# A change to a kernel

A Trainium2 kernel in raw Bass. Each change is traced through the code before it is run; then its result is given, and at the end why.

## The inputs

From the reference program:

~~~python
kernel_name = 'mk_sandwich_d1_jaxref_r8_37dac5'
~~~

The reference program's inputs, by name, type and shape:

~~~text
L0_attn_x: float32 [2, 1024, 128]
L0_attn_gamma_in: float32 [128]
L0_attn_Wq: float32 [128, 1024]
L0_attn_Wk: float32 [128, 1024]
L0_attn_Wv: float32 [128, 1024]
L0_attn_gnn_w: float32 [2, 64, 64]
L0_attn_gnn_b: float32 [2, 64]
L0_attn_lin_w: float32 [64, 64]
L0_attn_lin_b: float32 [64]
L0_attn_Wo: float32 [1024, 128]
L0_attn_gamma_out: float32 [128]
L0_ffn_wqkv: float32 [2, 128, 1536]
L0_ffn_q_scale: float32 [2, 64]
L0_ffn_k_scale: float32 [2, 64]
L0_ffn_wo: float32 [2, 512, 128]
L0_ffn_ln_g: float32 [2, 128]
L0_ffn_ln_b: float32 [2, 128]
L0_ffn_w1: float32 [2, 128, 682]
L0_ffn_b1: float32 [2, 682]
L0_ffn_w2: float32 [2, 341, 128]
L0_ffn_b2: float32 [2, 128]
~~~

## The kernel

This version passes the check below. Parts that the changes do not touch are left out, as marked.

~~~python
from contextlib import ExitStack
import numpy as np
import concourse.bass as bass
from concourse import mybir
F32 = mybir.dt.float32
F32R = mybir.dt.float32r
BF16 = mybir.dt.bfloat16
ACT = mybir.ActivationFunctionType
ALU = mybir.AluOpType
AX = mybir.AxisListType
P = 128
NB, NT, DM = 2, 1024, 128
NBLK = NT // P
HA, DH = 16, 64
HB = 8
INNER = HB * DH
HID = 341
DEPTH = 2
EPS = 1e-5
BIG = float(2.0 ** 100)
class Eng:
    def __init__(self, sem):
        self.sem, self.n, self.ops, self.seen = sem, 0, [], {}
    def need(self, *marks):
        for m in marks:
            if m is not None and self.seen.get(id(m[0]), 0) < m[1]:
                self.seen[id(m[0])] = m[1]
                self.ops.append((m[0], m[1]))
    def do(self, fn, sig=True):
        if sig:
            self.n += 1
        self.ops.append((fn, sig))
        return (self.sem, self.n) if sig else None
    def dma(self, fn, sem, count):
        self.ops.append((fn, sem, count))
    def emit(self, eng):
        for op in self.ops:
            if len(op) == 3:
                op[0](eng).then_inc(op[1], 16)
            elif callable(op[0]):
                ins = op[0](eng)
                if op[1]:
                    ins.then_inc(self.sem, 1)
            else:
                eng.wait_ge(op[0], op[1])
def program(nc, I, OUT):
    with ExitStack() as ctx:
# ... lines 48 to 52 left out
        def ar(n):
            return sb([P, n])[:, :]
        def sem(name):
            return ctx.enter_context(nc.semaphore(name))
        pe, dve, act, pool, sp = (Eng(sem("s_" + n)) for n in ("pe", "dve", "act", "pool", "sp"))
        PS = ctx.enter_context(nc.psum_tensor("PS", [P, 8 * 512], F32))
        bank_free = [[] for _ in range(8)]
        def bank(k, n=1):
            return PS[:, k * 512:(k + n) * 512]
        def own(k, n=1):
            for b in range(k, k + n):
                pe.need(*bank_free[b])
        def free(k, *marks):
            bank_free[k] = list(marks)
        nload = [0]
        def load(dst, src, after=()):
            s = sem(f"ld{nload[0]}")
            nload[0] += 1
            sp.need(*after)
            sp.dma(lambda e: e.dma_start(dst, src), s, 16)
            return (s, 16)
        x0 = sb([P, 16, DM])
        x_tiles = I["L0_attn_x"].rearrange("b (k p) d -> p (b k) d", p=P)
        m_x = load(x0[:], x_tiles)
        identF = sb([P, P])
# ... lines 78 to 83 left out
        identB = sb([P, P], BF16)
        half = sb([P, 16])
# ... lines 86 to 123 left out
        def layernorm(dst, src, m_src, ks=range(16), gam=None, m_gam=None, bet=None):
            ks = list(ks)
            a, z = ks[0], ks[-1] + 1
            for k in ks:
                dve.need(m_src(k))
                m = dve.do(lambda e, k=k: e.bn_stats(st6[:, k, :], src[:, k, :]))
            dve.need(m)
            for k in ks:
                m = dve.do(lambda e, k=k: e.bn_aggr(mv[:, k, :], st6[:, k, :]))
            dve.need(m)
            m = dve.do(lambda e: e.tensor_scalar(rs[:, a:z], mv[:, a:z, 1], EPS, None, ALU.add))
            pool.need(m, m_half)
            m = pool.do(lambda e: e.tensor_tensor(rs[:, a:z], rs[:, a:z], half[:, a:z], ALU.pow))
            dve.need(m, m_gam)
            out = {}
            for k in ks:
                out[k] = dve.do(lambda e, k=k: e.tensor_scalar(dst[:, k, :], src[:, k, :], mv[:, k, 0:1], rs[:, k:k + 1],
                                                               ALU.subtract, ALU.mult))
            for t, op in ((gam, ALU.mult), (bet, ALU.add)):
                if t is not None:
                    dve.need(out[ks[-1]])
                    m = dve.do(lambda e, t=t, op=op: e.tensor_tensor(dst[:, a:z, :], dst[:, a:z, :],
                                                                    t[:].unsqueeze(1).broadcast_to([P, z - a, DM]), op))
                    out = {k: m for k in ks}
            return out
# ... lines 149 to 216 left out
        VL = [sb([P, 8, 66], F32R) for _ in range(R3)]
# ... lines 218 to 264 left out
        S = [dict() for _ in range(NH)]
# ... lines 266 to 269 left out
        def proj(t):
# ... lines 271 to 276 left out
            for i, (which, T1) in enumerate((("k", K1[r]), ("q", Q1[r]))):
                sc = 0.125 if which == "q" else 1.0
                for c in range(2):
                    bk = 6 + c
# ... lines 281 to 287 left out
                    mh = act.do(lambda e, T1=T1, sl=sl, bk=bk, sc=sc: e.activation(T1[:, sl], bank(bk), ACT.Copy, scale=sc))
# ... lines 289 to 301 left out
            for c in range(2):
                bk = 6 + c
# ... lines 304 to 308 left out
                pv = bank(bk).rearrange("p (k d) -> p k d", k=4)
                ks = slice(4 * c, 4 * c + 4)
                act.need(mm, old(t - R3, "n6"), old(t - R3, "av"))
                a1 = act.do(lambda e, pv=pv, ks=ks: e.copy(vF[r][:, ks, :], pv[:, :, 0:DH]))
                a2 = act.do(lambda e, pv=pv, ks=ks: e.copy(vW[r][:, ks, :], pv[:, :, DH:P]))
                a3 = act.do(lambda e, pv=pv, ks=ks: e.copy(VH[r][:, ks, 0:DH], pv[:, :, 0:DH]))
                dve.need(a3)
                d1 = dve.do(lambda e, pv=pv, ks=ks: e.tensor_tensor(VL[r][:, ks, 0:DH], pv[:, :, 0:DH],
                                                                    f32(VH[r][:, ks, 0:DH]), ALU.subtract))
                free(bk, a3, d1)
                s["va"], s["vl"] = a3, d1
            pool.need(a1, *m_gb)
            s["vb"] = pool.do(lambda e: e.tensor_tensor(vB[r][:, :, :], vF[r][:, :, :],
                                                        gb[:, 0:1, :].broadcast_to([P, 8, DH]), ALU.add))
        def smax(t):
            r, s = t % R3, S[t]
            pe.need(s["ql"], s["kl"], s["q2"], m_cmB)
            for ib in range(8):
                w = (ib + 1) * P
                b0 = 0 if ib >= 4 else ib % 2
                nb = 2 if ib >= 4 else 1
                own(b0, nb)
                for c in range(nb):
                    lo, hi = c * 512, min(w, (c + 1) * 512)
                    pe.do(lambda e, b0=b0, c=c, lo=lo, hi=hi, ib=ib, last=(hi == w): e.matmul(
                        bank(b0 + c)[:, 0:hi - lo], Q1[r][:, ib * P:(ib + 1) * P], K1[r][:, lo:hi],
                        start=True, stop=not last), False)
                d0 = (ib * P) % 512
                mm = pe.do(lambda e, bb=b0 + nb - 1, d0=d0: e.matmul(bank(bb)[:, d0:d0 + P], identB[:], cmB[:, 0, :],
                                                                     start=False, stop=True))
                dve.need(mm, old(t - 2, "mrow_pe"))
                md = dve.do(lambda e, b0=b0, nb=nb, w=w, ib=ib: e.tensor_reduce(
                    nm[t % 2][:, ib:ib + 1], bank(b0, nb)[:, 0:w], AX.X, ALU.max, negate=True))
                for k in range(nb):
                    free(b0 + k, md)
# ... lines 344 to 348 left out
        def mrow(t):
            r, s = t % R3, S[t]
            pe.need(s["nm"], m_idR)
            for c in range(2):
                own(6 + c)
# ... lines 354 to 357 left out
                s["q2m"] = act.do(lambda e, c=c: e.copy(Q2[r][64:66, c * 512:(c + 1) * 512], bank(6 + c)[64:66, :]))
                free(6 + c, s["q2m"])
# ... lines 360 to 362 left out
        def scores(t, fill):
# ... lines 364 to 367 left out
            def av(k):
                c, jb, i0, n, o = tiles[k]
                if jb == 0:
                    own(4)
                pe.need(ready[k])
                dst = bank(4)[0:66, i0 - c * 512:512]
                pe.do(lambda e: e.matmul(dst, VH[r][:, jb, :], Eh[:, o:o + n], start=(jb == 0), stop=False), False)
                pe.do(lambda e: e.matmul(dst, VL[r][:, jb, :], Eh[:, o:o + n], start=False, stop=False), False)
                mm = pe.do(lambda e: e.matmul(dst, VH[r][:, jb, :], El[:, o:o + n], start=False, stop=(jb == 4 * c + 3)))
                if jb == 4 * c + 3:
                    act.need(mm, old(t - 1, "g0"))
                    s["rt"] = act.do(lambda e: e.copy(RT[:, c * 512:(c + 1) * 512], bank(4)[0:66, :]))
                    free(4, s["rt"])
                s["av"] = mm
            for k, (c, jb, i0, n, o) in enumerate(tiles):
                bk = 2 + k % 2
                own(bk)
                diag = jb >= 4 * c
                mm = pe.do(lambda e, bk=bk, jb=jb, i0=i0, n=n: e.matmul(bank(bk)[:, 0:n], K1[r][:, jb * P:(jb + 1) * P],
                                                                        Q1[r][:, i0:i0 + n], start=True, stop=False), False)
                mm = pe.do(lambda e, bk=bk, jb=jb, i0=i0, n=n, d=diag: e.matmul(
                    bank(bk)[:, 0:n], K2[r][:, jb * P:(jb + 1) * P], Q2[r][:, i0:i0 + n], start=False, stop=not d), not diag)
                if diag:
                    mm = pe.do(lambda e, bk=bk: e.matmul(bank(bk)[:, 0:P], identB[:], cmB[:, 1, :], start=False, stop=True))
# ... lines 392 to 394 left out
                me = act.do(lambda e, bk=bk, n=n, q=q: e.activation(Es[:, q, 0:n], bank(bk)[:, 0:n], ACT.Exp))
                free(bk, me)
                dve.need(me, old(t - 1, "l2"))
                mh = dve.do(lambda e, n=n, q=q, o=o: e.tensor_copy(Eh[:, o:o + n], Es[:, q, 0:n]))
                if diag:
                    dve.need(old(t - 2, "gz"), s.get("e") or old(t - 1, "e"))
                    s["e"] = dve.do(lambda e, q=q, jb=jb: e.scalar_tensor_tensor(
                        dscr[:, 0:P], Es[:, q, 0:P], 1.0, identF[:], ALU.mult, ALU.mult, accum_out=eD[u][:, jb:jb + 1]))
                dve.need(mh)
# ... lines 404 to 406 left out
                if k >= LAG:
                    av(k - LAG)
            fill()
            for k in range(len(tiles) - LAG, len(tiles)):
                av(k)
        def bc(ap):
            return ap.unsqueeze(2).broadcast_to([P, 8, DH])
        def graph1(t):
            r, u, s = t % R3, t % 2, S[t]
            pe.need(s["rt"], *m_wg)
            own(4)
            for k in range(8):
                mz = pe.do(lambda e, k=k: e.matmul(bank(4)[:, k:k + 1], RT[64:66, k * P:(k + 1) * P], identF[64:66, 64:65],
                                                   start=True, stop=True), k == 7)
            gm = []
            for c in range(2):
                own(6 + c)
# ... lines 424 to 427 left out
                gm.append(mm)
# ... lines 429 to 432 left out
            free(4, a)
# ... lines 434 to 436 left out
            b_ = dve.do(lambda e: e.tensor_tensor(g[:, 3, :], g[:, 0, :], g[:, 1, :], ALU.add))
            c_ = dve.do(lambda e: e.reciprocal(g[:, 2, :], g[:, 0, :]))
            dve.need(b_)
            d_ = dve.do(lambda e: e.reciprocal(g[:, 3, :], g[:, 3, :]))
            s["gz"] = d_
            pool.need(a, s["va"], old(t - 1, "n3"))
            n2 = pool.do(lambda e: e.tensor_tensor(t1, vW[r], bc(g[:, 1, :]), ALU.mult))
            dve.need(n2, d_, c_, *gm)
            dve.need(old(t - 2, "ofT"))
            for c in range(2):
                ks = slice(4 * c, 4 * c + 4)
                pv = bank(6 + c).rearrange("p (k d) -> p k d", k=4)
                n1 = dve.do(lambda e, ks=ks, pv=pv: e.tensor_tensor(OF[t % 2][:, ks, 0:DH], pv[:, :, 0:DH],
                                                                    bc(g[:, 2, :])[:, ks, :], ALU.mult))
                n3 = dve.do(lambda e, ks=ks, pv=pv: e.tensor_tensor(t1[:, ks, :], t1[:, ks, :], pv[:, :, DH:P], ALU.add))
                free(6 + c, n3)
            s["o1"] = n1
            dve.need(n3)
            n4 = dve.do(lambda e: e.tensor_tensor(t1, t1, bc(g[:, 3, :]), ALU.mult))
            dve.need(n4, s["vb"], old(t - 1, "ge1"))
            n6 = dve.do(lambda e: e.tensor_tensor(t2, t1, vB[r], ALU.add))
            s["n3"] = s["n6"] = n6
            act.need(n6, old(t - 2, "fuse"))
            s["ge1"] = act.do(lambda e: e.activation(fF[u], t2, ACT.Gelu))
            act.need(s["ge1"], old(t - 1, "l2"))
            a = act.do(lambda e: e.copy(F2[:, :, 0:DH], fF[u]))
            pool.need(s["ge1"], old(t - 1, "gl"))
            p = pool.do(lambda e: e.tensor_tensor(gf, fF[u], bc(g[:, 1, :]), ALU.mult))
            dve.need(a, old(t - 1, "l2"))
            d1 = dve.do(lambda e: e.tensor_tensor(F2[:, :, DH:P], fF[u], f32(F2[:, :, 0:DH]), ALU.subtract))
            act.need(p)
            a2 = act.do(lambda e: e.copy(G2[:, :, 0:DH], gf))
            dve.need(a2, p)
            s["gl"] = dve.do(lambda e: e.tensor_tensor(G2[:, :, DH:P], gf, f32(G2[:, :, 0:DH]), ALU.subtract))
            s["f2"] = [a, d1, a2, s["gl"]]
        def graph2(t):
            u, s = t % 2, S[t]
            pe.need(*s["f2"])
            for c in range(2):
                own(5)
                for (cc, jb, i0, n, o) in tiles:
                    if cc != c:
                        continue
                    dst = bank(5)[:, i0 - c * 512:512]
                    pe.do(lambda e, d=dst, jb=jb, n=n, o=o: e.matmul(d, F2[:, jb, :], Eh[:, o:o + n],
                                                                     start=(jb == 0), stop=False), False)
                    pe.do(lambda e, d=dst, jb=jb, n=n, o=o: e.matmul(d, F2[:, jb, :], El[:, o:o + n],
# ... lines 484 to 488 left out
                s["rt2"] = act.do(lambda e, c=c: e.copy(RT2[:, c * 512:(c + 1) * 512], bank(5)))
                free(5, s["rt2"])
            s["l2"] = mm
        def graph2b(t):
            u, s = t % 2, S[t]
            own(5)
# ... lines 495 to 500 left out
            fb = pool.do(lambda e: e.tensor_tensor(fB, fF[u], gb[:, 1:2, :].broadcast_to([P, 8, DH]), ALU.add))
            s["fuse"] = fb
            dve.need(mm, fb)
            p1 = dve.do(lambda e: e.tensor_tensor(t3, bank(5).rearrange("p (k d) -> p k d", k=8), bc(gZ[u][:, 3, :]), ALU.mult))
            free(5, p1)
            s["p1"] = p1
            dve.need(p1, old(t - 1, "ge2"))
            s["p2"] = dve.do(lambda e: e.tensor_tensor(t4, t3, fB, ALU.add))
            act.need(s["p2"], s["o1"])
            s["ge2"] = act.do(lambda e: e.activation(OF[t % 2][:, :, DH:P], t4, ACT.Gelu))
        def tail(t):
# ... lines 512 to 514 left out
            for c in range(2):
                own(6 + c)
                for k in range(4):
                    mm = pe.do(lambda e, c=c, k=k: e.transpose(bank(6 + c)[:, k * P:(k + 1) * P], OF[t % 2][:, 4 * c + k, :],
                                                               identF[:]), k == 3)
                act.need(mm, old(t - 1, "y"))
                a = act.do(lambda e, c=c: e.copy(OFT[:, c * 512:(c + 1) * 512], bank(6 + c)))
                free(6 + c, a)
            s["ofT"] = mm
            pe.need(a)
            for c in range(2):
                own(6 + c)
                for k in range(4):
                    mm = pe.do(lambda e, c=c, k=k: e.matmul(bank(6 + c)[:, k * P:(k + 1) * P],
                                                            OFT[:, (4 * c + k) * P:(4 * c + k + 1) * P], WO[:, h, :],
                                                            start=True, stop=True), k == 3)
                dve.need(mm, m_Y if t == 0 else S[t - 1]["yd"])
                ks = slice(8 * b + 4 * c, 8 * b + 4 * c + 4)
                d = dve.do(lambda e, c=c, ks=ks: e.tensor_tensor(Y[:, ks, :], Y[:, ks, :],
                                                                 bank(6 + c).rearrange("p (k d) -> p k d", k=4), ALU.add))
                free(6 + c, d)
            s["y"], s["yd"] = mm, d
        t3 = ar(512).rearrange("p (k d) -> p k d", k=8)
        t4 = ar(512).rearrange("p (k d) -> p k d", k=8)
        proj(0)
        smax(0)
        mrow(0)
        for t in range(NH + 2):
            if t + 1 < NH:
                proj(t + 1)
                smax(t + 1)
            if 0 <= t - 1 < NH:
                graph2(t - 1)
            def fill():
                if 0 <= t - 1 < NH:
                    graph2b(t - 1)
                if t + 1 < NH:
                    mrow(t + 1)
            if t < NH:
                scores(t, fill)
            else:
                fill()
            if 0 <= t - 2 < NH:
                tail(t - 2)
            if t < NH:
                graph1(t)
        m_y = S[NH - 1]["yd"]
        m = layernorm(Y, Y, lambda k: m_y, gam=gam_out, m_gam=m_gout)
        mm_ = m[15]
        m = layernorm(Y, Y, lambda k: mm_)
        dve.need(m[15])
        m_x1 = dve.do(lambda e: e.tensor_tensor(x0[:], x0[:], Y, ALU.add))
        own(7)
        fence = (pe.do(lambda e: e.transpose(bank(7)[:, 0:P], identF[:], identF[:])), m_x1,
                 act.do(lambda e: e.copy(fsc[:, 0:1], identF[:, 0:1])), pool.do(lambda e: e.memset(fsc[:, 1:2], 0.0)))
        free(7, fence[0])
        for q in (pe, dve, act, pool, sp):
            q.need(*fence)
        first.close()
        scope[0] = ctx
        X = ar(2048).rearrange("p (k d) -> p k d", k=16)
        ffn(nc, I, ctx, locals())
        block = ctx.enter_context(nc.Block())
        block.sync(lambda e: sp.emit(e))
        block.tensor(lambda e: pe.emit(e))
        block.vector(lambda e: dve.emit(e))
        block.scalar(lambda e: act.emit(e))
        block.gpsimd(lambda e: pool.emit(e))
def ffn(nc, I, ctx, g):
    pe, dve, act, pool, sp = (g[n] for n in ("pe", "dve", "act", "pool", "sp"))
# ... lines 585 to 870 stand in the diff
    causal[0] = np.where(i[None, :] <= i[:, None], 0.0, -BIG)
    causal[1] = causal[0].T
    j = np.arange(2 * P) - P
    diff = i[:, None] - j[None, :]
    band = np.where((diff >= 0) & (diff <= 64), 0.0, -BIG).astype(np.float32)
    f = np.float32
    hidx = np.arange(0, DH, 2, dtype=f)
    inv = (f(1.0) / np.power(f(10000.0), hidx / f(DH))).astype(f)
    t = np.arange(NT, dtype=f)
    fr = (t[:, None] * inv[None, :]).astype(f)
    fr = np.concatenate([fr, fr], -1).astype(np.float64)
    base = ((hidx + f(0.4 * DH)) / f(1.4 * DH)).astype(f)
    power = ((t - NT // 2) / f(32.0)).astype(f)
    sc = base[None, :].astype(np.float64) ** power[:, None].astype(np.float64)
# ... lines 885 to 891 stand in the diff
    from concourse.bass_utils import run_bass_kernel_spmd
    nc = bacc.Bacc("TRN2", target_bir_lowering=False, num_devices=1)
    arrays = {k: np.ascontiguousarray(v) for k, v in inputs.items()}
    arrays.update(constants())
    I = {k: nc.dram_tensor("in_" + k, a.shape, mybir.dt.from_np(a.dtype), kind="ExternalInput").ap() for k, a in arrays.items()}
    out = nc.dram_tensor("out_0", (NB, NT, DM), F32, kind="ExternalOutput").ap()
    program(nc, I, out)
    r = run_bass_kernel_spmd(nc, [{"in_" + k: a for k, a in arrays.items()}], core_ids=[0])
    return r.results[0]["out_0"]
~~~

## The check

Each version is built for the chip and then run in the instruction-level simulator with its race detector on. The run must end, and the outputs must be finite and agree with the reference within bounds. A version can fail by a data race, a semaphore race, a deadlock, NaN or inf, wrong values, a read of memory that it has not written, or a refusal by the build. The simulator fills memory that was never written with NaN and refuses most reads of bytes that still belong to an earlier tile.

## Change 1, to the kernel above

~~~diff
--- before.py
+++ after.py
@@ -585,286 +585,366 @@
     X, x0, ar, load, bank, own, free, sb, layernorm = (g[n] for n in (
         "X", "x0", "ar", "load", "bank", "own", "free", "sb", "layernorm"))
     identF, identB, sem, half, fence, OUT = (g[n] for n in ("identF", "identB", "sem", "half", "fence", "OUT"))
-    F = list(fence)
+    W3 = 192
     wqkv = ar(1536)
     wo = ar(512).rearrange("p (c n) -> p c n", c=4)
     w1 = ar(2 * HID)
     w2 = ar(384).rearrange("p (c n) -> p c n", c=3)
-    tab = ar(4 * 512).rearrange("p (s k d) -> p s k d", s=4, k=8)
-    tabl = ar(4 * 512).rearrange("p (s k d) -> p s k d", s=4, k=8)
-    qks = ar(4 * DH).rearrange("p (s d) -> p s d", s=4)
-    lgb = ar(3 * DM).rearrange("p (s d) -> p s d", s=3)
+    tab = ar(4 * 512).rearrange("p (f k s d) -> p f k s d", f=2, k=8, s=2)
+    tabl = ar(4 * 512).rearrange("p (f k s d) -> p f k s d", f=2, k=8, s=2)
+    qks = ar(4 * DH).rearrange("p (f s d) -> p f s d", f=2, s=2)
+    lnp = ar(2)
+    b2 = ar(DM)
     b1 = ar(2 * HID)
     H = ar(2048).rearrange("p (k d) -> p k d", k=16)
     HT = ar(2048)
-    qk = [ar(1024) for _ in range(2)]
-    qr = ar(1024)
+    qr = [ar(1024) for _ in range(2)]
     tm = ar(1024)
     sq = ar(1024)
-    ss = [ar(16) for _ in range(2)]
+    ss = [ar(16) for _ in range(3)]
     KT = ar(4 * 1024).rearrange("p (c n) -> p c n", c=4)
-    QT = ar(512).rearrange("p (c n) -> p c n", c=4)
+    QT = [ar(512).rearrange("p (c n) -> p c n", c=4) for _ in range(2)]
     V = ar(8 * 512).rearrange("p (k n) -> p k n", k=8)
-    E = ar(8 * 256).rearrange("p (h n) -> p h n", h=8)
+    VP = ar(8 * 512).rearrange("p (k n) -> p k n", k=8)
+    E = ar(8 * W3).rearrange("p (h n) -> p h n", h=8)
     ET = ar(8 * 256).rearrange("p (h n) -> p h n", h=8)
-    nmx = ar(8)
-    Z = ar(8)
-    rZ = ar(8)
+    nmx = [ar(8) for _ in range(2)]
+    sc8 = [ar(8) for _ in range(2)]
+    Z = [ar(8) for _ in range(2)]
+    rZ = [ar(8) for _ in range(2)]
     O = ar(512)
     OT = ar(512)
-    A = ar(HID)
-    G = ar(HID)
-    PT = ar(384).rearrange("p (c n) -> p c n", c=3)
+    A = [ar(HID) for _ in range(2)]
+    G = [ar(HID) for _ in range(2)]
+    PT = [ar(384).rearrange("p (c n) -> p c n", c=3) for _ in range(2)]
     bandF = ar(256)
     band = sb([P, 256], BF16)
     m_band = load(bandF, I["c_band"])
     dve.need(m_band)
     m_bandB = dve.do(lambda e: e.tensor_copy(band[:], bandF))
-    m_tab = load(tab, I["c_rot"].rearrange("s (k p) d -> p s k d", p=P))
+    m_tab = [load(tab[:, f], I["c_rot"][f].rearrange("(k p) s d -> p k s d", p=P)) for f in range(2)]
     m_h0 = dve.do(lambda e: e.memset(H[:, :, :], 0.0))
     m = layernorm(X, x0, lambda k: None)
-    m_X = m[15]
-    m_res = None
-    last_h = m_h0
-    rel = F
-    s_sh = sem("shift")
-    nsh = [0]
-    def shifted(m_src, m_free):
+    m_X = {k: m[15] for k in range(16)}
+    rel = list(fence)
+    s_shift = [sem("shift0"), sem("shift1")]
+    nsh = [0, 0]
+    def shifted(b, m_src, m_free):
         sp.need(m_src, *m_free)
-        for b in range(NB):
-            k0 = 8 * b
-            sp.dma(lambda e, k0=k0: e.dma_start(H[1:P, k0:k0 + 8, 64:128], X[0:P - 1, k0:k0 + 8, 64:128]), s_sh, 16)
-            sp.dma(lambda e, k0=k0: e.dma_start(H[0:1, k0 + 1:k0 + 8, 64:128], X[P - 1:P, k0:k0 + 7, 64:128]), s_sh, 16)
-            nsh[0] += 2
-        dve.need(m_src, *m_free)
-        d = dve.do(lambda e: e.tensor_copy(H[:, :, 0:64], X[:, :, 0:64]))
-        return [d, (s_sh, 16 * nsh[0])]
-    def transposed(m_src, m_free):
-        pe.need(*m_src)
+        k0, s_sh = 8 * b, s_shift[b]
+        sp.dma(lambda e: e.dma_start(H[1:P, k0:k0 + 8, 64:128], X[0:P - 1, k0:k0 + 8, 64:128]), s_sh, 16)
+        sp.dma(lambda e: e.dma_start(H[0:1, k0 + 1:k0 + 8, 64:128], X[P - 1:P, k0:k0 + 7, 64:128]), s_sh, 16)
+        nsh[b] += 2
+        pool.need(m_src, *m_free)
+        d = pool.do(lambda e: e.tensor_copy(H[:, k0:k0 + 8, 0:64], X[:, k0:k0 + 8, 0:64]))
+        return [d, (s_sh, 16 * nsh[b])]
+    def transposed(m_src, m_free, affine):
+        out = {}
         for q in range(4):
+            pe.need(*m_src[q // 2])
             own(q)
             for r in range(4):
                 t = pe.do(lambda e, q=q, r=r: e.transpose(bank(q)[:, r * P:(r + 1) * P], H[:, 4 * q + r, :], identF[:]), r == 3)
             act.need(t, *m_free)
-            a = act.do(lambda e, q=q: e.copy(HT[:, q * 512:(q + 1) * 512], bank(q)))
+            if affine:
+                a = act.do(lambda e, q=q: e.activation(HT[:, q * 512:(q + 1) * 512], bank(q), ACT.Identity,
+                                                       bias=lnp[:, 1:2], scale=lnp[:, 0:1]))
+            else:
+                a = act.do(lambda e, q=q: e.copy(HT[:, q * 512:(q + 1) * 512], bank(q)))
             free(q, a)
-        return t, a
-    hfree = [m_h0]
+            out.update({4 * q + r: a for r in range(4)})
+        return t, out
+    zero_rows = [m_h0, m_h0]
+    t_h = None
     htfree = []
+    last = {}
     for l in range(DEPTH):
         m_w = [load(wqkv, I["L0_ffn_wqkv"][l], after=rel), load(wo, I["L0_ffn_wo"][l].rearrange("(c p) n -> p c n", p=P)),
-               load(w1, I["L0_ffn_w1"][l]),
-               load(w2[:, 0:2, :], I["L0_ffn_w2"][l][0:256, :].rearrange("(c p) n -> p c n", p=P)),
-               load(w2[0:85, 2, :], I["L0_ffn_w2"][l][256:HID, :]),
-               load(lgb[:, 0, :], I["L0_ffn_ln_g"][l:l + 1, :].broadcast_to([P, DM])),
-               load(lgb[:, 1, :], I["L0_ffn_ln_b"][l:l + 1, :].broadcast_to([P, DM])),
-               load(lgb[:, 2, :], I["L0_ffn_b2"][l:l + 1, :].broadcast_to([P, DM])),
+               load(b2, I["L0_ffn_b2"][l:l + 1, :].broadcast_to([P, DM])),
                load(b1, I["L0_ffn_b1"][l:l + 1, :].broadcast_to([P, 2 * HID]))]
+        m_w2 = [load(w1, I["L0_ffn_w1"][l]),
+                load(w2[:, 0:2, :], I["L0_ffn_w2"][l][0:256, :].rearrange("(c p) n -> p c n", p=P)),
+                load(w2[0:85, 2, :], I["L0_ffn_w2"][l][256:HID, :]),
+                load(lnp[:, 0:1], I["L0_ffn_ln_g"][l].rearrange("(d a) -> d a", a=1)),
+                load(lnp[:, 1:2], I["L0_ffn_ln_b"][l].rearrange("(d a) -> d a", a=1))]
+        m_s = []
         for s, name in enumerate(("L0_ffn_q_scale", "L0_ffn_k_scale")):
             src = I[name][l:l + 1, :]
-            m_w += [load(qks[:, 2 * s, :], src.broadcast_to([P, DH])),
-                    load(qks[:, 2 * s + 1, 0:32], src[:, 32:64].broadcast_to([P, 32])),
-                    load(qks[:, 2 * s + 1, 32:64], src[:, 0:32].broadcast_to([P, 32]))]
-        pool.need(m_tab, *m_w)
-        for s in range(4):
-            m_tl = pool.do(lambda e, s=s: e.tensor_tensor(tabl[:, s, :, :], tab[:, s, :, :],
-                                                          qks[:, s:s + 1, :].broadcast_to([P, 8, DH]), ALU.mult))
-        mh = shifted(m_X, hfree)
-        t_h, m_HT = transposed(mh, htfree)
-        hfree = [t_h]
-        prev = dict()
-        for k in range(16):
-            kb, b = k % 8, k // 8
-            pe.need(m_HT, *m_w)
-            mq = []
+            m_s += [load(qks[:, 0, s, :], src.broadcast_to([P, DH])),
+                    load(qks[:, 1, s, 0:32], src[:, 32:64].broadcast_to([P, 32])),
+                    load(qks[:, 1, s, 32:64], src[:, 0:32].broadcast_to([P, 32]))]
+        pool.need(*m_tab, *m_s, last.get("rot"))
+        for f in range(2):
+            for s in range(2):
+                m_tl = pool.do(lambda e, s=s, f=f: e.tensor_tensor(tabl[:, f, :, s, :], tab[:, f, :, s, :],
+                                                                   qks[:, f, s:s + 1, :].broadcast_to([P, 8, DH]), ALU.mult))
+        mh = [shifted(b, m_X[8 * b + 7], [zero_rows[b], t_h]) for b in range(NB)]
+        t_h, m_HT = transposed(mh, htfree, False)
+        B = [dict() for _ in range(16)]
+        def at(k, key):
+            return B[k].get(key) if k >= 0 else last.get((key, k))
+        def qkv(k):
+            s, kb, u = B[k], k % 8, k % 2
+            pe.need(m_HT[k], *m_w)
             for c in range(3):
                 own(c)
-                mq.append(pe.do(lambda e, c=c, k=k: e.matmul(bank(c), HT[:, k * P:(k + 1) * P], wqkv[:, c * 512:(c + 1) * 512],
-                                                             start=True, stop=True)))
-            act.need(mq[2], prev.get("av1"), prev.get("av"))
-            a_v = act.do(lambda e, kb=kb: e.copy(V[:, kb, :], bank(2)))
-            free(2, a_v)
-            act.need(mq[1], prev.get("ss"))
-            a_s = act.do(lambda e: e.activation(sq, bank(0, 2), ACT.Square))
-            dve.need(a_s)
-            u = k % 2
-            d = dve.do(lambda e, u=u: e.tensor_reduce(ss[u], sq.rearrange("p (s d) -> p s d", d=DH), AX.X, ALU.add))
-            dve.need(d)
-            prev["ss"] = d
-            d = dve.do(lambda e, u=u: e.tensor_scalar(ss[u], ss[u], 1e-24, None, ALU.max))
-            pool.need(d)
-            p = pool.do(lambda e, u=u: e.tensor_tensor(ss[u], ss[u], half[:], ALU.pow))
-            dve.need(p, prev.get("sum"))
-            d = dve.do(lambda e, u=u: e.tensor_tensor(qk[0].rearrange("p (s d) -> p s d", d=DH),
-                                                      bank(0, 2).rearrange("p (s d) -> p s d", d=DH),
-                                                      ss[u].unsqueeze(2).broadcast_to([P, 16, DH]), ALU.mult))
-            free(0, d)
-            free(1, d)
-            m_qn = d
-            dve.need(d, m_tl)
-            pool.need(d)
-            q4 = qk[0].rearrange("p (s h d) -> p s h d", s=2, d=DH)
+                s["qkv%d" % c] = pe.do(lambda e, c=c: e.matmul(bank(c), HT[:, k * P:(k + 1) * P], wqkv[:, c * 512:(c + 1) * 512],
+                                                               start=True, stop=True))
+            s["HT"] = s["qkv2"]
+            act.need(s["qkv2"], at(k - 1, "ss"), at(k - 7, "av"))
+            m_sq = [act.do(lambda e, c=c: e.activation(sq[:, c * 512:(c + 1) * 512], bank(c), ACT.Square)) for c in range(2)]
+            a_s = m_sq[1]
+            act.do(lambda e: e.copy(V[:, kb, :], bank(2)), False)
+            s["v"] = act.do(lambda e: e.copy(VP[0:64, kb, :], bank(2)[64:P, :]))
+            free(2, s["v"])
+            pv = bank(0, 2).rearrange("p (s h d) -> p s h d", s=2, d=DH)
+            r4 = qr[u].rearrange("p (s h d) -> p s h d", s=2, d=DH)
             t4 = tm.rearrange("p (s h d) -> p s h d", s=2, d=DH)
-            r4 = qr.rearrange("p (s h d) -> p s h d", s=2, d=DH)
-            dve.need(prev.get("tq"))
-            for s in range(2):
-                ds = dve.do(lambda e, s=s, kb=kb: e.tensor_tensor(r4[:, s, :, :], q4[:, s, :, :],
-                                                                  tabl[:, 2 * s, kb:kb + 1, :].broadcast_to([P, 8, DH]), ALU.mult))
+            dve.need(s["qkv1"], m_tl, at(k - 2, "tqk"), at(k - 1, "rot"))
+            for i in range(2):
+                dve.need(m_sq[i])
+                d = dve.do(lambda e, i=i: e.tensor_tensor(r4[:, i], pv[:, i], tabl[:, 0, kb, i:i + 1, :].broadcast_to([P, 8, DH]),
+                                                          ALU.mult))
                 for hf in range(2):
-                    dt = dve.do(lambda e, s=s, kb=kb, hf=hf: e.tensor_tensor(
-                        t4[:, s, :, 32 * hf:32 * hf + 32], q4[:, s, :, 32 - 32 * hf:64 - 32 * hf],
-                        tabl[:, 2 * s + 1, kb:kb + 1, 32 * hf:32 * hf + 32].broadcast_to([P, 8, 32]), ALU.mult))
-            dve.need(dt, ds)
-            d = dve.do(lambda e: e.tensor_tensor(qr, qr, tm, ALU.add))
-            prev["sum"] = d
-            pe.need(d)
-            for s in range(2):
-                own(3 + s)
+                    d = dve.do(lambda e, i=i, hf=hf: e.tensor_tensor(
+                        t4[:, i, :, 32 * hf:32 * hf + 32], pv[:, i, :, 32 - 32 * hf:64 - 32 * hf],
+                        tabl[:, 1, kb, i:i + 1, 32 * hf:32 * hf + 32].broadcast_to([P, 8, 32]), ALU.mult))
+                free(i, d)
+            w = k % 3
+            dve.need(a_s, at(k - 3, "sc8"), at(k - 3, "kn"))
+            d2 = dve.do(lambda e: e.tensor_reduce(ss[w], sq.rearrange("p (s d) -> p s d", d=DH), AX.X, ALU.add))
+            s["ss"] = d2
+            dve.need(d2, d)
+            s["rot"] = dve.do(lambda e: e.tensor_tensor(qr[u], qr[u], tm, ALU.add))
+            d2 = dve.do(lambda e: e.tensor_scalar(ss[w], ss[w], 1e-24, None, ALU.max))
+            pool.need(d2)
+            p = pool.do(lambda e: e.tensor_tensor(ss[w], ss[w], half[:], ALU.pow))
+            dve.need(p, s["rot"], at(k - 2, "exp"))
+            s["kn"] = dve.do(lambda e: e.tensor_tensor(r4[:, 1], r4[:, 1], ss[w][:, 8:16].unsqueeze(2).broadcast_to([P, 8, DH]),
+                                                       ALU.mult))
+            s["sc8"] = dve.do(lambda e: e.tensor_scalar(sc8[u].rearrange("p (j c) -> p c j", j=2),
+                                                        ss[w][:, 0:8].rearrange("p (c j) -> p c j", j=2), 8.0, None, ALU.mult))
+        def qkT(k):
+            s, kb, u = B[k], k % 8, k % 2
+            for i in range(2):
+                own(2 + i)
+                pe.need(s["kn"] if i else s["rot"])
                 for c in range(4):
-                    t = pe.do(lambda e, s=s, c=c: e.transpose(bank(3 + s)[:, c * P:(c + 1) * P],
-                                                              qr[:, s * 512 + c * P:s * 512 + (c + 1) * P], identF[:]), c == 3)
-                act.need(t, prev.get("s_pe"))
-                dstT = QT if s == 0 else KT[:, :, kb * P:(kb + 1) * P]
-                a = act.do(lambda e, s=s, dstT=dstT: e.copy(dstT, bank(3 + s).rearrange("p (c n) -> p c n", c=4)))
-                free(3 + s, a)
-            prev["tq"] = t
-            pe.need(a, m_bandB)
-            lo = 0 if kb else P
-            own(4, 4)
-            for hp in range(4):
-                for j in range(2):
-                    bk, o = 4 + 2 * j + hp // 2, 256 * (hp % 2)
-                    rows = slice(64 * j, 64 * j + 64)
-                    t = pe.do(lambda e, bk=bk, o=o, rows=rows, hp=hp, kb=kb, lo=lo: e.matmul(
-                        bank(bk)[:, o + lo:o + 256], QT[rows, hp, :], KT[rows, hp, kb * P - P + lo:kb * P + P],
+                    t = pe.do(lambda e, i=i, c=c: e.transpose(bank(2 + i)[:, c * P:(c + 1) * P],
+                                                              qr[u][:, i * 512 + c * P:i * 512 + (c + 1) * P], identF[:]), c == 3)
+                act.need(t, at(k - 2, "sc"))
+                dst = KT[:, :, kb * P:(kb + 1) * P] if i else QT[u]
+                a = act.do(lambda e, i=i, dst=dst: e.copy(dst, bank(2 + i).rearrange("p (c n) -> p c n", c=4)))
+                free(2 + i, a)
+            s["tqk"], s["qkT"] = t, a
+        sv = bank(4, 4).rearrange("p (b q) -> p b q", b=4)
+        def scores(k):
+            s, kb, u = B[k], k % 8, k % 2
+            lo = 0 if kb else DH
+            s["lo"] = lo
+            pe.need(s["qkT"], m_bandB)
+            for b in range(4):
+                own(4 + b)
+                j = b // 2
+                rows = slice(64 * j, 64 * j + 64)
+                for q in range(2):
+                    hp = 2 * (b % 2) + q
+                    o = W3 * q
+                    pe.do(lambda e, b=b, o=o, rows=rows, hp=hp: e.matmul(
+                        bank(4 + b)[:, o + lo:o + W3], QT[u][rows, hp, :], KT[rows, hp, kb * P - DH + lo:kb * P + P],
                         start=True, stop=False), False)
-                    t = pe.do(lambda e, bk=bk, o=o, lo=lo: e.matmul(bank(bk)[:, o + lo:o + 256], identB[:],
-                                                                    band[:, lo:256], start=False, stop=True))
-            prev["s_pe"] = t
-            sv = bank(4, 4).rearrange("p (h n) -> p h n", h=8)
-            dve.need(t, prev.get("exp"))
-            d = dve.do(lambda e, lo=lo: e.tensor_reduce(nmx, sv[:, :, lo:256], AX.X, ALU.max, negate=True))
-            dve.need(d)
-            d = dve.do(lambda e: e.tensor_scalar(nmx, nmx, 8.0, None, ALU.mult))
-            act.need(d, prev.get("te"), prev.get("rz"))
-            for at in range(8):
-                h = 2 * (at % 4) + at // 4
-                a = act.do(lambda e, h=h, at=at, lo=lo: e.activation(E[:, h, lo:256], sv[:, at, lo:256], ACT.Exp,
-                                                                     bias=nmx[:, at:at + 1], scale=8.0, accum_out=Z[:, h:h + 1]))
-                if at % 2:
-                    free(4 + at // 2, a)
-            prev["exp"] = a
-            dve.need(a)
-            rz = dve.do(lambda e: e.reciprocal(rZ, Z))
-            prev["rz"] = rz
-            pe.need(a)
-            nc_ = 2 if kb else 1
-            for hp in range(4):
-                bk = 4 + hp
-                own(bk)
-                for j in range(2):
-                    for w in range(2 - nc_, 2):
-                        t = pe.do(lambda e, bk=bk, j=j, w=w, hp=hp: e.transpose(
-                            bank(bk)[:, 256 * j + w * P:256 * j + w * P + P], E[:, 2 * hp + j, w * P:w * P + P], identF[:]))
-                act.need(t, prev.get("av"))
-                dve.need(t, prev.get("av"))
-                q = act if hp % 2 == 0 else dve
-                cp = (lambda e, o, i: e.copy(o, i)) if q is act else (lambda e, o, i: e.tensor_copy(o, i))
-                a = q.do(lambda e, cp=cp, bk=bk, hp=hp, lo=lo: cp(e, ET[:, 2 * hp:2 * hp + 2, lo:256],
-                                                                  bank(bk).rearrange("p (h n) -> p h n", h=2)[:, :, lo:256]))
-                free(bk, a)
-                pe.need(a) if hp == 3 else None
-                if hp == 2:
-                    a2 = a
-            pe.need(a2, a_v)
-            prev["te"] = t
+                    t = pe.do(lambda e, b=b, o=o: e.matmul(bank(4 + b)[:, o + lo:o + W3], identB[:], band[:, DH + lo:256],
+                                                           start=False, stop=True), q == 1)
+                dve.need(t, at(k - 2, "exp"))
+                pb = bank(4 + b)[:, 0:2 * W3].rearrange("p (q n) -> p q n", q=2)
+                d = dve.do(lambda e, b=b, pb=pb: e.tensor_reduce(nmx[u][:, 2 * b:2 * b + 2], pb[:, :, lo:W3], AX.X, ALU.max,
+                                                                 negate=True))
+                dve.need(d)
+                d = dve.do(lambda e, b=b: e.tensor_tensor(nmx[u][:, 2 * b:2 * b + 2], nmx[u][:, 2 * b:2 * b + 2],
+                                                          sc8[u][:, 2 * b:2 * b + 2], ALU.mult))
+                act.need(d, at(k - 1, "te"), at(k - 2, "rz"))
+                for q in range(2):
+                    a = act.do(lambda e, b=b, q=q, pb=pb: e.activation(
+                        E[:, 2 * b + q, lo:W3], pb[:, q, lo:W3], ACT.Exp, bias=nmx[u][:, 2 * b + q:2 * b + q + 1],
+                        scale=sc8[u][:, 2 * b + q:2 * b + q + 1], accum_out=Z[u][:, 2 * b + q:2 * b + q + 1]))
+                free(4 + b, a)
+                s["exp%d" % b] = a
+            s["sc"], s["exp"] = t, a
+            dve.need(a, at(k - 2, "o"))
+            s["rz"] = dve.do(lambda e: e.reciprocal(rZ[u], Z[u]))
+        def eT(k):
+            s = B[k]
+            lo = s["lo"]
+            for b in range(4):
+                own(4 + b)
+                pe.need(s["exp%d" % b])
+                for q in range(2):
+                    t = pe.do(lambda e, b=b, q=q: e.transpose(bank(4 + b)[:, 256 * q + P:256 * q + 256], E[:, 2 * b + q, DH:W3],
+                                                              identF[:]), q == 1)
+                if lo == 0:
+                    for q in range(2):
+                        t = pe.do(lambda e, b=b, q=q: e.transpose(bank(4 + b)[0:DH, 256 * q:256 * q + P], E[:, 2 * b + q, 0:DH],
+                                                                  identF[:]), q == 1)
+                pb = bank(4 + b).rearrange("p (q n) -> p q n", q=2)
+                q, cp = (act, "copy") if b % 2 else (dve, "tensor_copy")
+                q.need(t, at(k - 1, "av"))
+                fn = (lambda e, o, i: e.copy(o, i)) if b % 2 else (lambda e, o, i: e.tensor_copy(o, i))
+                a = q.do(lambda e, b=b, pb=pb, fn=fn: fn(e, ET[:, 2 * b:2 * b + 2, P:256], pb[:, :, P:256]))
+                if lo == 0:
+                    a = q.do(lambda e, b=b, pb=pb, fn=fn: fn(e, ET[0:DH, 2 * b:2 * b + 2, 0:P], pb[0:DH, :, 0:P]))
+                free(4 + b, a)
+                s["eT%d" % b] = a
+            s["te"] = t
+        def av(k):
+            s, kb, u = B[k], k % 8, k % 2
             own(3)
-            for h in range(8):
-                for w in range(2 - nc_, 2):
-                    t = pe.do(lambda e, h=h, w=w, kb=kb, nc_=nc_: e.matmul(
-                        bank(3)[:, h * DH:(h + 1) * DH], ET[:, h, w * P:w * P + P], V[:, kb - 1 + w, h * DH:(h + 1) * DH],
-                        start=(w == 2 - nc_), stop=(w == 1)))
-            prev["av1"], prev["av"] = prev.get("av"), t
-            dve.need(t, rz, prev.get("to"))
-            d = dve.do(lambda e: e.tensor_tensor(O.rearrange("p (h d) -> p h d", h=8),
-                                                 bank(3).rearrange("p (h d) -> p h d", h=8),
-                                                 rZ.unsqueeze(2).broadcast_to([P, 8, DH]), ALU.mult))
-            free(3, d)
-            pe.need(d)
+            pe.need(s["v"], *(s["eT%d" % b] for b in range(4)))
+            for n in range(8):
+                h = 2 * (n % 4) + n // 4
+                dst = bank(3)[:, n * DH:(n + 1) * DH]
+                t = pe.do(lambda e, n=n, h=h, dst=dst: e.matmul(dst, ET[:, n, P:256], V[:, kb, h * DH:(h + 1) * DH],
+                                                                start=True, stop=(s["lo"] > 0)), n == 7)
+                if s["lo"] == 0:
+                    t = pe.do(lambda e, n=n, h=h, dst=dst: e.matmul(dst, ET[0:DH, n, 0:P], VP[0:DH, kb - 1, h * DH:(h + 1) * DH],
+                                                                    start=False, stop=True), n == 7)
+            s["av"] = t
+            dve.need(t, s["rz"], at(k - 1, "to"))
+            s["o"] = dve.do(lambda e: e.tensor_tensor(O.rearrange("p (c j d) -> p j c d", c=4, j=2),
+                                                      bank(3).rearrange("p (j c d) -> p j c d", j=2, c=4),
+                                                      rZ[u].rearrange("p (j c) -> p j c", j=2).unsqueeze(3).broadcast_to([P, 2, 4, DH]),
+                                                      ALU.mult))
+            free(3, s["o"])
+        def out(k):
+            s = B[k]
+            pe.need(s["o"])
             own(3)
             for c in range(4):
-                t = pe.do(lambda e, c=c: e.transpose(bank(3)[:, c * P:(c + 1) * P], O[:, c * P:(c + 1) * P], identF[:]))
-            prev["to"] = t
-            act.need(t, prev.get("wo"))
+                t = pe.do(lambda e, c=c: e.transpose(bank(3)[:, c * P:(c + 1) * P], O[:, c * P:(c + 1) * P], identF[:]), c == 3)
+            s["to"] = t
+            act.need(t, at(k - 1, "wo"))
             a = act.do(lambda e: e.copy(OT, bank(3)))
             free(3, a)
+            return a
+        def out2(k, a):
+            s = B[k]
             pe.need(a)
             own(3)
             for c in range(4):
                 t = pe.do(lambda e, c=c: e.matmul(bank(3)[:, 0:P], OT[:, c * P:(c + 1) * P], wo[:, c, :],
-                                                  start=(c == 0), stop=(c == 3)))
-            prev["wo"] = t
-            dve.need(t, m_X, *mh)
-            d = dve.do(lambda e, k=k: e.tensor_tensor(X[:, k, :], X[:, k, :], bank(3)[:, 0:P], ALU.add))
+                                                  start=(c == 0), stop=(c == 3)), c == 3)
+            s["wo"] = t
+            dve.need(t, *mh[k // 8])
+            d = dve.do(lambda e: e.tensor_tensor(X[:, k, :], X[:, k, :], bank(3)[:, 0:P], ALU.add))
             free(3, d)
-        m_X = d
-        htfree = [prev["wo"]]
-        mh = shifted(m_X, hfree)
-        dve.need(mh[1])
-        m = layernorm(H, H, lambda k: mh[0], gam=lgb[:, 0, :], m_gam=None, bet=lgb[:, 1, :])
-        t_h, m_HT = transposed([m[15]], htfree)
+            m_X[k] = d
+        qkv(0)
+        qkT(0)
+        for k in range(17):
+            if k < 16:
+                scores(k)
+            if k > 0:
+                av(k - 1)
+            if k + 1 < 16:
+                qkv(k + 1)
+            if k > 0:
+                a = out(k - 1)
+            if k < 16:
+                eT(k)
+            if k > 0:
+                out2(k - 1, a)
+            if k + 1 < 16:
+                qkT(k + 1)
+        last = {"rot": B[15]["rot"]}
+        for k in range(16):
+            for key, m in B[k].items():
+                last[(key, k - 16)] = m
+        dve.need(*m_w)
+        mhs = [shifted(b, m_X[8 * b + 7], [t_h]) for b in range(NB)]
+        mn = []
+        for b in range(NB):
+            dve.need(mhs[b][1])
+            m = layernorm(H, H, lambda k, b=b: mhs[b][0], ks=range(8 * b, 8 * b + 8))
+            mn.append([m[8 * b + 7]])
+        act.need(*m_w2)
+        t_h, m_HT = transposed(mn, [B[15]["HT"]], True)
         dve.need(t_h)
-        zs = [dve.do(lambda e, b=b: e.memset(H[0:1, 8 * b, 64:128], 0.0)) for b in range(NB)]
-        hfree = [t_h] + zs
-        prev = dict()
-        for k in range(16):
-            pe.need(m_HT)
-            b0 = 2 * (k % 2)
-            mq = []
-            for c in range(2):
+        zero_rows = [dve.do(lambda e, b=b: e.memset(H[0:1, 8 * b, 64:128], 0.0)) for b in range(NB)]
+        for b in range(NB):
+            ks = slice(8 * b, 8 * b + 8)
+            dve.need(*mhs[0], *mhs[1])
+            d = dve.do(lambda e, ks=ks: e.tensor_tensor(X[:, ks, :], X[:, ks, :], b2.unsqueeze(1).broadcast_to([P, 8, DM]), ALU.add))
+        dve.need(d)
+        C = [dict() for _ in range(16)]
+        def atc(k, key):
+            return C[k].get(key) if k >= 0 else last.get((key, k))
+        def up(k):
+            s, u = C[k], k % 2
+            pe.need(m_HT[k], *m_w2)
+            b0 = 2 * u
+            for c in (1, 0):
                 own(b0 + c)
-                mq.append(pe.do(lambda e, c=c, k=k, b0=b0: e.matmul(bank(b0 + c)[:, 0:HID], HT[:, k * P:(k + 1) * P],
-                                                                    w1[:, c * HID:(c + 1) * HID], start=True, stop=True)))
-            dve.need(mq[1], prev.get("tp"))
-            d1 = dve.do(lambda e, b0=b0: e.tensor_tensor(G, bank(b0 + 1)[:, 0:HID], b1[:, HID:2 * HID], ALU.add))
+                s["w1%d" % c] = pe.do(lambda e, c=c: e.matmul(bank(b0 + c)[:, 0:HID], HT[:, k * P:(k + 1) * P],
+                                                              w1[:, c * HID:(c + 1) * HID], start=True, stop=True))
+            dve.need(s["w11"], atc(k - 2, "tp"))
+            d1 = dve.do(lambda e: e.tensor_tensor(G[u], bank(b0 + 1)[:, 0:HID], b1[:, HID:2 * HID], ALU.add))
             free(b0 + 1, d1)
-            d2 = dve.do(lambda e, b0=b0: e.tensor_tensor(A, bank(b0)[:, 0:HID], b1[:, 0:HID], ALU.add))
+            dve.need(s["w10"])
+            d2 = dve.do(lambda e: e.tensor_tensor(A[u], bank(b0)[:, 0:HID], b1[:, 0:HID], ALU.add))
             free(b0, d2)
             act.need(d1)
-            a = act.do(lambda e: e.activation(G, G, ACT.Gelu))
-            dve.need(a, d2)
-            d = dve.do(lambda e: e.tensor_tensor(G, G, A, ALU.mult))
+            a = act.do(lambda e: e.activation(G[u], G[u], ACT.Gelu))
+            s["ge"] = (a, d2)
+        def mid(k):
+            s, u = C[k], k % 2
+            dve.need(*s["ge"])
+            d = dve.do(lambda e: e.tensor_tensor(G[u], G[u], A[u], ALU.mult))
             pe.need(d)
-            own(4)
+            bk = 4 + u
+            own(bk)
             for c in range(3):
                 n = min(P, HID - c * P)
-                t = pe.do(lambda e, c=c, n=n: e.transpose(bank(4)[0:n, c * P:(c + 1) * P], G[:, c * P:c * P + n], identF[:]))
-            prev["tp"] = t
-            act.need(t, prev.get("w2"))
-            a = act.do(lambda e: e.copy(PT[:, 0:2, :], bank(4)[:, 0:256].rearrange("p (c n) -> p c n", c=2)))
-            a = act.do(lambda e: e.copy(PT[0:85, 2, :], bank(4)[0:85, 256:384]))
-            free(4, a)
-            pe.need(a)
-            own(5)
+                t = pe.do(lambda e, c=c, n=n: e.transpose(bank(bk)[0:n, c * P:(c + 1) * P], G[u][:, c * P:c * P + n], identF[:]),
+                          c == 2)
+            s["tp"] = t
+            act.need(t, atc(k - 2, "w2"))
+            act.do(lambda e: e.copy(PT[u][:, 0:2, :], bank(bk)[:, 0:256].rearrange("p (c n) -> p c n", c=2)), False)
+            a = act.do(lambda e: e.copy(PT[u][0:85, 2, :], bank(bk)[0:85, 256:384]))
+            free(bk, a)
+            s["pt"] = a
+        def down(k):
+            s, u = C[k], k % 2
+            bk = 6 + u
+            pe.need(s["pt"])
+            own(bk)
             for c in range(3):
                 n = min(P, HID - c * P)
-                t = pe.do(lambda e, c=c, n=n: e.matmul(bank(5)[:, 0:P], PT[0:n, c, :], w2[0:n, c, :],
-                                                       start=(c == 0), stop=(c == 2)))
-            prev["w2"] = t
+                t = pe.do(lambda e, c=c, n=n: e.matmul(bank(bk)[:, 0:P], PT[u][0:n, c, :], w2[0:n, c, :],
+                                                       start=(c == 0), stop=(c == 2)), c == 2)
+            s["w2"] = t
             dve.need(t)
-            d = dve.do(lambda e, k=k: e.tensor_tensor(X[:, k, :], X[:, k, :], bank(5)[:, 0:P], ALU.add))
-            free(5, d)
-            dve.need(d)
-            d = dve.do(lambda e, k=k: e.tensor_tensor(X[:, k, :], X[:, k, :], lgb[:, 2, :], ALU.add))
-        m_X = d
-        rel = [d, t]
-    m = layernorm(X, X, lambda k: m_X)
+            m_X[k] = dve.do(lambda e: e.tensor_tensor(X[:, k, :], X[:, k, :], bank(bk)[:, 0:P], ALU.add))
+            free(bk, m_X[k])
+        for k in range(18):
+            if k < 16:
+                up(k)
+            if 0 <= k - 1 < 16:
+                mid(k - 1)
+            if 0 <= k - 2 < 16:
+                down(k - 2)
+        for k in range(16):
+            for key, m in C[k].items():
+                last[(key, k - 16)] = m
+        htfree = [C[15]["w10"]]
+        rel = [m_X[15], C[15]["w2"]]
+    m = layernorm(X, X, lambda k: m_X[k])
     dve.need(m[15])
-    d = dve.do(lambda e: e.tensor_tensor(x0[:], x0[:], X, ALU.add))
     s_out = sem("s_out")
-    sp.need(d)
-    sp.dma(lambda e: e.dma_start(OUT.rearrange("b (k p) d -> p (b k) d", p=P), x0[:]), s_out, 16)
-    sp.ops.append((s_out, 16))
+    for b in range(NB):
+        ks = slice(8 * b, 8 * b + 8)
+        d = dve.do(lambda e, ks=ks: e.tensor_tensor(x0[:, ks, :], x0[:, ks, :], X[:, ks, :], ALU.add))
+        sp.need(d)
+        sp.dma(lambda e, b=b, ks=ks: e.dma_start(OUT[b].rearrange("(k p) d -> p k d", p=P), x0[:, ks, :]), s_out, 16)
+    sp.ops.append((s_out, 32))
 def constants():
     i = np.arange(P)
     causal = np.zeros((2, P, P), np.float32)
@@ -885,7 +965,7 @@
     sc = np.concatenate([sc, sc], -1)
     sign = np.concatenate([-np.ones(DH // 2), np.ones(DH // 2)])
     cos, sin = np.cos(fr), np.sin(fr) * sign
-    rot = np.stack([cos * sc, sin * sc, cos / sc, sin / sc]).astype(f)
+    rot = np.stack([np.stack([cos * sc, cos / sc], 1), np.stack([sin * sc, sin / sc], 1)]).astype(f)
     return {"c_ident": np.eye(P, dtype=f), "c_causal": causal, "c_band": band, "c_rot": rot}
 def kernel(**inputs):
     import concourse.bacc as bacc
~~~

### Trace

1. Hunks in diff order.
- Buffers: `tab`/`tabl` become [f,k,s,d]; `qr`, `QT`, `nmx`, `Z`, `rZ`, `A`, `G`, `PT` doubled, `ss` now three; new `VP`, `lnp`, `b2` and the pair `sc8`; `E` is 8×192.
- `shifted`: per batch, semaphores `shift0/1`, copy moved to `pool`.
- `transposed`: optional affine on ACT, banks 0-3.
- Loads split into `m_w`, `m_w2`, `m_s`.
- Attention as stages `qkv` (banks 0-2), `qkT` (2-3), `scores`/`eT` (4-7), `av`/`out`/`out2` (3).
- FFN as `up` (0-3), `mid` (4-5), `down` (6-7).
- Two output DMAs on `s_out`; `rot` restacked.

2. Is the cross-partition copy legal? `e.copy(VP[0:64, kb, :], bank(2)[64:P, :])` reads PSUM from partition 64 and writes SBUF from partition 0, both through dim 0 at quadrant starts. The Trainium skill does not say whether ScalarE may shift partitions; this stays open as a build risk. `lnp` is loaded as [128,1] columns of 4 bytes; builder handling of such a DMA is unseen too.

3. Space. New floats per partition: VP 4096, QT 512, A/G 682, PT 384, lnp and b2 130, small ones about 50; removed: one 1024 block (`qk` 2048 out, `qr` 1024 in), E 512, lgb 384. Net about 3930 floats, near 15 KiB. The `ffn` total is about 30,700 floats, 120 KiB, plus what survives `first.close()`. The definition of `sb` is left out, so the total cannot be formed.

4. Banks 0, 1 in `qkv`: can ACT and DVE read one bank together? ACT squares bank 0 then bank 1; DVE does `dve.need(m_sq[i])` before reading `pv[:, i]`. DVE on bank 0 overlaps ACT on bank 1 only. `free(i, d)` follows both readers. Bank 2: two ACT copies, `free(2, s["v"])`; the unsignalled `V` copy precedes it. The PSUM page of the Trainium skill calls the ScalarE queue strict FIFO, so `pe.need(s["v"])` covers both.

5. V and VP overwrite. `qkv(k)` writes slot k%8. `V[kb]` was read by av(k-8), `VP[kb]` by av(k-7). `at(k - 7, "av")` is a PE mark, and matmuls complete in program order, which covers both. For l=1, k=0 the key is ("av", -7) = B[9]; `VP[7]` is never read, and qkv follows av(15) on PE through `s["qkv2"]`. Closed.

6. `sq`, `tm`, `ss`, `qr`. `sq`: `at(k - 1, "ss")`. `tm`: `at(k - 1, "rot")`. `qr[u]`: `at(k - 2, "tqk")`. `ss[w]`: `at(k - 3, "sc8")`. `sc8[u]` rewrite: `at(k - 2, "exp")`; for k=2, qkv(2) is issued in trip 1 after scores(0), so the mark exists. `rot` waits on `d2, d`. Is `sc8` complete before its DVE read in `scores`? `kn` and `sc8` are consecutive marks n, n+1. In `scores(k)`, b=0: `dve.need(t, at(k - 2, "exp"))`, reduce, `dve.need(d)` with d a later mark on the DVE semaphore, then the multiply. That wait passes n+1. ACT then waits on the multiply. Closed.

7. KT and QT. `qkT(k)` waits `at(k - 2, "sc")`. `QT[u]` was last read by scores(k-2). `KT` block kb is read by scores(k-8) and (k-7). At k=8 block 0 is written; scores(7) reads columns 832:1024. ACT also waits on `t`, a transpose issued after scores(k-1). No overlap.

8. PSUM accumulation in `scores`. Bank 4+b, q=0: start at columns lo:192, band added; then q=1 start at 192+lo:384, band added. The second start clears bits after group 0 has finished. Row tiles: j = b//2, so banks 4, 5 use rows 0:64, banks 6, 7 rows 64:128. The band matmul uses all 128 rows after a 64-row matmul into the same bank; the warning concerns different row tiles of one tiling mode, and these two overlap in rows. The DVE max on bank 4+b precedes the exps through `act.need(d, ...)`. In `av`, n: start with 128 rows, then add with rows 0:64, columns n*64; groups are sequential.

9. Values. Band column c is key offset c-128, allowed diff 0..64. Query 0 needs keys -64..0, so the window from kb*128-64 with `band[:, 64:256]` is complete; kb=0 uses lo=64, `band[:, 128:256]`, K columns 0:128. Slot n=2b+q has j=n//4, hp=n%4, head 2hp+j, matching `h = 2 * (n % 4) + n // 4`. `sc8` view "(j c) -> c j" against `ss` "(c j) -> c j" writes slot 4j+c from head 2c+j, times 8. exp(sc8·s − sc8·max) equals the old form, since rotation is linear and sc8 > 0; `scale` as pointer is allowed per the ScalarE page of the Trainium skill. Masked: −2^100·sc8 overflows only if sc8 > 2^28, meaning a near-zero q; token 0 has its unshifted half nonzero. `O` (c j d) gives head order 2c+j. `VP[kb-1]` holds keys 64:128 of the prior block, matching `E[:, :, 0:64]`. `c_rot[f]` is (1024, 2, 64): s=0 q table, s=1 k table, f=1 sin with swapped scales. Consistent.

10. Unwritten reads. At kb=0 `E[..., 64:192]` is written and only that is transposed; `ET[0:64, :, 0:P]` is read only when lo==0, after being written. In `eT` the copies read `pb[:, :, P:256]` and `pb[0:DH, :, 0:P]`, both written. `free(4 + b, a)` takes the last copy on one engine. `E` rewrite: `at(k - 1, "te")`; `ET` rewrite: `at(k - 1, "av")`, issued earlier in the same trip. `av` needs all four `eT` marks.

11. Bank 3 order in trip k: av(k-1), out, out2, qkT(k+1); each calls `own` after the prior `free`. Every waited mark is issued earlier in program order, so no cycle. `Z[u]`: `at(k - 2, "rz")`; `rZ[u]`: `at(k - 2, "o")`, av(k-2) issued in trip k-1. The reciprocal waits on the last exp.

12. `shifted`. Each semaphore gets 32 per call and is waited at the full 32·calls; the next call's DMAs wait `m_X`, which follows `dve.need(t, *mh[k // 8])`. H rewrite waits `t_h`; for l=1 also `zero_rows[b]`. The H layernorm writes precede `t_h`. The shared `st6`/`mv`/`rs` use disjoint k ranges per batch. `m_X[7]` covers blocks 0..7 as DVE marks. First layernorm reads `x0` after the fence. Affine: after transposing, the feature is the partition, so `lnp` as scale and bias is right; `act.need(*m_w2)` precedes.

13. Reloads for l=1. `after=rel` blocks SP until `m_X[15]` and `C[15]["w2"]`. `lnp` readers (ACT) precede up(15) through `m_HT`; `b1`, `b2` readers are earlier DVE marks; `qks` readers (`m_tl`) were waited by DVE. `tabl` rewrite: `last.get("rot")` = B[15] rot. At l=0 `last` is empty. `b1` reads follow `dve.need(*m_w)`. `m_band`, `m_tab` are issued after SP's fence wait.

14. FFN. `b2` is added to X after both shift reads (`*mhs[0], *mhs[1]`), then `dve.need(d)`. `G[u]`/`A[u]` rewrite: `atc(k - 2, "tp")`, mid(k-2) issued in the prior trip; it follows the G·A multiply. `PT[u]`: mid(k) runs in trip k+1, down(k-2) in trip k, so "w2" exists. `HT` rewrite: `htfree` = last `w10`; `B[15]["HT"]` for the second. `G[u]` in layer 1, k=0, uses `last[("tp", -2)]`, set from C.

15. Output: two DMAs, one wait at 32, the full sum. The x0 adds follow `dve.need(m[15])`.

16. Weighing. No certain fault appears in the printed lines. The riskiest new accesses are the DVE read of banks 0-1 beside the ACT squares, closed by `dve.need(m_sq[i])`, and the `VP` reuse, closed by `at(k - 7, "av")`. Left open are build acceptance of the partition-shifting copy and the `lnp` load, and SBUF space. The forecast is a pass, with a build refusal next.

Verdict before the run: it passes the check (chance of passing: 66 in 100).

### Result

The version passed the check.

## Why change 1 passed

A near version failed with a data race:

~~~text
PsumBankConflict: PSUM bank conflict (core 0): Activation READ(PS) and the earlier DVE READ(PS) both use PSUM bank 0, partitions 0-31, and nothing orders them: the earlier instruction is DVE instruction #2353 and engine Activation is only synchronized with DVE instructions through #2350.
Prior Instruction I-14865 : DVE TensorTensor out=[dt.float32@t92_set+32:[[1024, 128], [64, 8], [1, 32]]] in=[dt.float32@PS_set:[[4096, 128], [64, 8], [1, 32]], dt.float32@t83_set+1056:[[2048, 128], [0, 8], [1, 32]]] op=AluOpType.mult  update:S[s_dve]++1
[cut]
~~~

From that version to this one:

~~~diff
--- before.py
+++ after.py
@@ -693,5 +693,6 @@
             s["HT"] = s["qkv2"]
             act.need(s["qkv2"], at(k - 1, "ss"), at(k - 7, "av"))
-            a_s = act.do(lambda e: e.activation(sq, bank(0, 2), ACT.Square))
+            m_sq = [act.do(lambda e, c=c: e.activation(sq[:, c * 512:(c + 1) * 512], bank(c), ACT.Square)) for c in range(2)]
+            a_s = m_sq[1]
             act.do(lambda e: e.copy(V[:, kb, :], bank(2)), False)
             s["v"] = act.do(lambda e: e.copy(VP[0:64, kb, :], bank(2)[64:P, :]))
@@ -702,4 +703,5 @@
             dve.need(s["qkv1"], m_tl, at(k - 2, "tqk"), at(k - 1, "rot"))
             for i in range(2):
+                dve.need(m_sq[i])
                 d = dve.do(lambda e, i=i: e.tensor_tensor(r4[:, i], pv[:, i], tabl[:, 0, kb, i:i + 1, :].broadcast_to([P, 8, DH]),
                                                           ALU.mult))
@@ -708,6 +710,5 @@
                         t4[:, i, :, 32 * hf:32 * hf + 32], pv[:, i, :, 32 - 32 * hf:64 - 32 * hf],
                         tabl[:, 1, kb, i:i + 1, 32 * hf:32 * hf + 32].broadcast_to([P, 8, 32]), ALU.mult))
-            free(0, d, a_s)
-            free(1, d, a_s)
+                free(i, d)
             w = k % 3
             dve.need(a_s, at(k - 3, "sc8"), at(k - 3, "kn"))
~~~

Banks 0 and 1 in `qkv` are the weak place: ACT squares them and DVE now reads them for the rotation. The deciding rule is on the PSUM page of the Trainium skill: two engines on one bank and quadrant collide, read against read included. The message applies the same rule.

In the near version DVE waited, before the rotation reads, on `s["qkv1"]` but not on the single `e.activation(sq, bank(0, 2), ACT.Square)`. The prior instruction I-14865 writes 8 runs of 32 columns from offset 32, reads PSUM at offset 0 and the table at 1056 = 1024 + 32. That is the `t4` multiply with i=0, hf=1, kb=0. The Activation instruction itself is cut from the message; the Square is ACT's only read of bank 0 in `qkv`, and the Square of the next `qkv` is held behind `free(0, d, a_s)`. `free(0, d, a_s)` held back only the next matmul, not the two readers.

Here the Square is split per bank into `m_sq`, and `dve.need(m_sq[i])` puts DVE's reads of bank i after ACT's. `free(i, d)` then follows both readers, so the next matmul and the next Square come after them. In the kernel before the change, DVE read `bank(0, 2)` only after `dve.need(a_s)`. A chip run of either version: not run.

The trace in hindsight. Step 4 decided it, naming `dve.need(m_sq[i])`. False steps:
- Step 3, "about 30,700 floats, 120 KiB": the `ffn` buffers sum to 148,072 bytes, about 145 KiB.
- Step 4, "overlaps ACT on bank 1 only": ACT's `V` and `VP` copies from bank 2 can overlap too, also a different bank.
- Step 14, "`last[("tp", -2)]`, set from C": `last = {"rot": ...}` is rebuilt from `B` before each FFN, so the lookup gives None; the wait on the later PE mark `s["w11"]` protects `G[u]`.

Step 2 rested on builder rules that are not shown and step 3 on the left-out definition of `sb`; step 9's nonzero q was a guess about inputs. The result settles that the build accepts the `VP` copy, the `lnp` loads and the space.

To carry over. When a pipelining change lets ScalarE and VectorE both read a matmul result from PSUM on one bank and quadrant, check that a wait orders the two readers per bank; each waiting on the matmul, or both being listed in the bank's release, does not order them.
